# A change to a kernel

A Trainium2 kernel in raw Bass for eight cores. Each change is traced through the code before it is run; then its result is given, and at the end why.

## The inputs

From the reference program:

~~~python
kernel_name = 'mk_seq_preln_d1_jaxref_1024_be196f'
def setup_inputs(seed: int = 0):
    np.random.seed(seed)
    _w = jnp.asarray
    def _L0_attn_setup():
        import jax, jax.numpy as jnp
        import numpy as np
        B, T, E = (2, 2048, 1024)
        H, DH = (16, 64)
        DKV = 256
        DR = 32
        def _rope(x):
            d = x.shape[-1]
            t = x.shape[-2]
            half = d // 2
            inv = 1.0 / 10000.0 ** (jnp.arange(half, dtype=jnp.float32) / half)
            ang = jnp.arange(t, dtype=jnp.float32)[:, None] * inv[None, :]
            cos, sin = (jnp.cos(ang), jnp.sin(ang))
            x1, x2 = (x[..., :half], x[..., half:])
            return jnp.concatenate([x1 * cos - x2 * sin, x2 * cos + x1 * sin], axis=-1)
        key = jax.random.key(seed)
        ks = jax.random.split(key, 9)
        s = 0.02
        return {'x': jax.random.normal(ks[0], (B, T, E), dtype=jnp.float32), 'Wq': jax.random.normal(ks[1], (E, H * DH), dtype=jnp.float32) * s, 'Wqr': jax.random.normal(ks[2], (E, H * DR), dtype=jnp.float32) * s, 'Wkr': jax.random.normal(ks[3], (E, DR), dtype=jnp.float32) * s, 'Wkvd': jax.random.normal(ks[4], (E, DKV), dtype=jnp.float32) * s, 'Wku': jax.random.normal(ks[5], (DKV, H * DH), dtype=jnp.float32) * s, 'Wvu': jax.random.normal(ks[6], (DKV, H * DH), dtype=jnp.float32) * s, 'Wo': jax.random.normal(ks[7], (E, E), dtype=jnp.float32) * s, 'lobo_log': jnp.zeros((H,), dtype=jnp.float32)}
    _L0_attn_in = _L0_attn_setup()
    def _L0_ffn_setup():
        import jax, jax.numpy as jnp
        import numpy as np
        HIDDEN = 1024
        INNER = 4096
        def _weight_quant(w):
            scale = 1.0 / jnp.clip(jnp.mean(jnp.abs(w)), 1e-05)
            wq = jnp.clip(jnp.round(w * scale), -1.0, 1.0) / scale
            return w + jax.lax.stop_gradient(wq - w)
        def _act_quant(x):
            scale = 127.0 / jnp.clip(jnp.max(jnp.abs(x), axis=-1, keepdims=True), 1e-05)
            xq = jnp.clip(jnp.round(x * scale), -128.0, 127.0) / scale
            return x + jax.lax.stop_gradient(xq - x)
        def _bitlinear(x, w):
            return jnp.einsum('bsi,oi->bso', _act_quant(x), _weight_quant(w))
        key = jax.random.key(seed)
        k0, k1, k2, k3 = jax.random.split(key, 4)
        x = jax.random.normal(k0, (4, 2048, HIDDEN), dtype=jnp.float32)
        w_gate = jax.random.normal(k1, (INNER, HIDDEN), dtype=jnp.float32) / np.sqrt(HIDDEN)
        w_up = jax.random.normal(k2, (INNER, HIDDEN), dtype=jnp.float32) / np.sqrt(HIDDEN)
        w_down = jax.random.normal(k3, (HIDDEN, INNER), dtype=jnp.float32) / np.sqrt(INNER)
        return {'x': x, 'w_gate': w_gate, 'w_up': w_up, 'w_down': w_down}
    _L0_ffn_in = _L0_ffn_setup()
    _d = {
        "L0_attn_x": _L0_attn_in["x"],
        "L0_attn_Wq": _L0_attn_in["Wq"],
        "L0_attn_Wqr": _L0_attn_in["Wqr"],
        "L0_attn_Wkr": _L0_attn_in["Wkr"],
        "L0_attn_Wkvd": _L0_attn_in["Wkvd"],
        "L0_attn_Wku": _L0_attn_in["Wku"],
        "L0_attn_Wvu": _L0_attn_in["Wvu"],
        "L0_attn_Wo": _L0_attn_in["Wo"],
        "L0_attn_lobo_log": _L0_attn_in["lobo_log"],
        "L0_ffn_w_gate": _L0_ffn_in["w_gate"],
        "L0_ffn_w_up": _L0_ffn_in["w_up"],
        "L0_ffn_w_down": _L0_ffn_in["w_down"],
    }
    _x0 = _d["L0_attn_x"]
    _d["L0_attn_x"] = jax.random.normal(jax.random.fold_in(jax.random.key(seed), 1), (16, 2048, 1024), dtype=_x0.dtype)
    del _x0
    return _d
~~~

## The kernel

This version passes the check below. Parts that the changes do not touch are left out, as marked.

~~~python
import math
from contextlib import ExitStack
import numpy as np
import ml_dtypes
import concourse.bass as bass
import concourse.mybir as mybir
from concourse.bass_utils import run_bass_kernel_spmd
F32 = mybir.dt.float32
BF16 = mybir.dt.bfloat16
FP8 = mybir.dt.float8e4
U32 = mybir.dt.uint32
AF = mybir.ActivationFunctionType
# ... lines 13 to 16 left out
T = 2048
E = 1024
H, DH, DR, DKV = 16, 64, 32, 256
INNER = 4096
NST = 16
NTILE = SEQ * NST
NPAIR = H // 2
# ... lines 24 to 27 left out
def host_constants():
# ... lines 29 to 39 left out
    c["c_tabq"] = np.concatenate(
        [np.full((DH, T), SCALE), cos * SCALE, sin * SCALE],
        axis=0).astype(np.float32)
    c["c_tabk"] = np.concatenate(
# ... lines 44 to 46 left out
def build_program():
# ... lines 48 to 51 left out
    def din(name, shape, dtype):
        d[name] = nc.dram_tensor(name, shape, dtype, kind="ExternalInput").ap()
    def dscr(name, shape, dtype):
        return nc.dram_tensor(name, shape, dtype, kind="Internal").ap()
    din("x", [SEQ, T, E], F32)
    din("wqp", [E, NPAIR * 256], F32)
    din("wkr2", [E, 128], F32)
    din("wkvd", [E, DKV], F32)
    din("wku", [DKV, E], F32)
    din("wvu", [DKV, E], F32)
    din("wo", [E, E], F32)
    din("lobo8", [128, 1], F32)
    din("wgT", [E, INNER], F32)
    din("wuT", [E, INNER], F32)
    din("wdT", [INNER, E], F32)
# ... lines 67 to 69 left out
    din("c_tabq", [128, T], F32)
    din("c_tabk", [128, 2 * T], F32)
    out_d = nc.dram_tensor("out", [SEQ, T, E], F32, kind="ExternalOutput").ap()
# ... lines 73 to 76 left out
    wo_scr = dscr("wo_scr", [128, 8 * E], BF16)
    def sb(name, shape, dtype, scope=ctx):
        return scope.enter_context(nc.sbuf_tensor(name, shape, dtype))
    def pst(name, shape, dtype, scope=ctx):
        return scope.enter_context(nc.psum_tensor(name, shape, dtype))
    def sem(name):
        return ctx.enter_context(nc.semaphore(name))
    def sems(name, n):
        return [sem("%s%d" % (name, b)) for b in range(n)]
    def need(eng, s, n):
        if n > 0:
            eng.wait_ge(s, n)
    class Own:
        def __init__(self, name):
            self.s = sem(name)
# ... lines 92 to 98 left out
    vown = Own("vector_done")
# ... lines 100 to 110 left out
    epsc = sb("epsc", [128, 1], F32)
# ... lines 112 to 114 left out
    const_in = sem("const_in")
    lobo_exp = sem("lobo_exp")
    with nc.Block() as blk:
        @blk.sync
        def _(sync):
            for name, buf in (("c_ident", c_ident), ("c_mask", c_mask),
                              ("c_onesf", c_onesf), ("lobo8", lb8)):
                sync.dma_start(out=buf[:], in_=d[name]).then_inc(const_in, 16)
# ... lines 123 to 129 left out
        def _(vector):
            vown.count(vector.memset(epsc[:], EPS))
# ... lines 132 to 134 left out
    dn_in, dn_rec, dn_out = sems("dn_in", 2), sem("dn_rec"), sem("dn_out")
    def sums_load(sync, s):
        need(sync, dn_out, 16 * s)
        for eo in range(2):
            sync.dma_start(
                out=dn[eo][:],
                in_=den_scr[s, :, 2 * eo:2 * eo + 2, :].rearrange(
                    "p h (c t) -> p (h c) t", c=8)).then_inc(dn_in[eo], 16)
# ... lines 143 to 161 left out
    V = sb("V", [128, NST * E], BF16, att)
    latT = sb("latT", [128, 2 * T], BF16, att)
    wkvd = sb("wkvd_bf", [128, 8 * DKV], BF16, att)
    wku = sb("wku_bf", [128, 2 * E], BF16, att)
    wvu = sb("wvu_bf", [128, 2 * E], BF16, att)
    wkr2 = sb("wkr2_bf", [128, 8 * 128], BF16, att)
    wq32 = sb("wq32", [128, 8 * 256], F32, att)
    wqb = [sb("wqb%d" % b, [128, 8 * 256], BF16, att) for b in range(2)]
# ... lines 170 to 173 left out
    tabq = sb("tabq", [128, T], F32, att)
    qtmp = [sb("qtmp%d" % b, [128, 512], F32, att) for b in range(2)]
    qswp = sb("qswp", [128, 512], F32, att)
# ... lines 177 to 188 stand in the diff
    a_v_ps, a_v = sem("a_v_ps"), sem("a_v")
    q_ps, q_tm, q_ev = sem("q_ps"), sem("q_times_table"), sem("q_evicted")
    k_ps, k_ev = sem("k_ps"), sem("k_evicted")
    wq_in, wq_bf = sem("wq_in"), sem("wq_bf16")
    w_row, w_sum, w_mean = sem("w_row"), sem("w_sum"), sem("w_mean")
    def q_matmul(tensor, ps, P, hd, c, k):
        a = 256 * k + 128 * hd
        return tensor.matmul(
            out=ps, lhsT=wqb[P % 2][:, a:a + 128],
            rhs=hT[:, T * k + 512 * c:T * k + 512 * (c + 1)],
            start=(k == 0), stop=(k == 7))
    def k_matmul(tensor, ps, p, hd, c, k):
        a = E * k + 64 * (2 * p + hd)
        return tensor.matmul(
            out=ps, lhsT=wku[:, a:a + 64],
            rhs=latT[:, T * k + 512 * c:T * k + 512 * (c + 1)],
            start=(k == 0), stop=(k == 1))
    def q_times_table(vector, ps, m, c):
        vector.wait_ge(q_ps, m + 1)
        need(vector, q_ev, m - 1)
        vector.tensor_tensor(qtmp[m % 2][:], ps,
                             tabq[:, 512 * c:512 * (c + 1)],
                             ALU.mult).then_inc(q_tm, 1)
    def q_evict(gpsimd, m, P, hd, c):
        q, tq = QT[P % 2][hd], qtmp[m % 2]
        cols = slice(512 * c, 512 * (c + 1))
        gpsimd.wait_ge(q_tm, m + 1)
# ... lines 216 to 224 left out
    def k_evict(scalar, ps, P, hd, c):
        scalar.copy(out=KT[P % 2][hd][0:64, 512 * c:512 * (c + 1)],
                    in_=ps).then_inc(k_ev, 1)
    def load_wq(sync, P):
        p = P % NPAIR
        sync.dma_start(
            out=wq32[:].rearrange("p (k n) -> p k n", k=8),
            in_=d["wqp"].rearrange("(k p) n -> p k n", p=128)[
# ... lines 233 to 239 stand in the diff
        bst = sb("bst%d" % s, [128, 2 * 12], F32, sc)
        mv = sb("mv%d" % s, [128, 2 * NST], F32, sc)
        sd = sb("sd%d" % s, [128, NST], F32, sc)
        rs = sb("rs%d" % s, [128, NST], F32, sc)
# ... lines 244 to 349 stand in the diff
                        in_=bst[:, 12 * (i % 2):12 * (i % 2) + 12]).then_inc(
                            a_st, 1)
                def hidden(i):
                    I = NST * s + i
                    vector.wait_ge(a_std, I + 1)
                    vown.count(vector.reciprocal(rs[:, i:i + 1],
                                                 sd[:, i:i + 1]))
# ... lines 357 to 363 stand in the diff
                def rope(c):
                    g = 4 * s + c
                    if c == 0:
                        vector.wait_ge(a_w_in[5], 16 * (s + 1))
                    vector.wait_ge(a_kr_ps, g + 1)
                    vown.count(vector.tensor_tensor(
                        kra[64:96, :], S[64:96, 1024:1536],
                        tabk[64:96, 512 * c:512 * (c + 1)], ALU.mult))
                    vector.tensor_tensor(
                        krb[64:96, :], S[64:96, 1536:2048],
                        tabk[64:96, T + 512 * c:T + 512 * (c + 1)],
                        ALU.mult).then_inc(a_kr, 1)
                    vown.settle(vector)
                    vector.wait_ge(a_kr, g + 1)
                    vector.tensor_tensor(
                        KT[0][0][64:96, 512 * c:512 * (c + 1)],
                        kra[64:96, :], krb[64:96, :],
                        ALU.add).then_inc(a_krd, 1)
                    vector.wait_ge(a_krd, g + 1)
                    for b, h in ((0, 1), (1, 0), (1, 1)):
                        vown.count(vector.tensor_copy(
                            out=KT[b][h][64:96, 512 * c:512 * (c + 1)],
                            in_=KT[0][0][64:96, 512 * c:512 * (c + 1)]))
                if s == 0:
                    for b in range(2):
                        for h in range(2):
                            vown.count(vector.memset(KT[b][h][96:128, :],
                                                     0.0))
                            vown.settle(vector)
# ... lines 393 to 411 stand in the diff
                        vector.tensor_reduce(
                            out=prow[:, wi:wi + 1],
                            in_=accb[:, 32 * wi:32 * wi + 32], axis=AX.X,
                            op=ALU.add).then_inc(w_row, 1)
                    vector.wait_ge(w_sum, 1)
                    vown.count(vector.tensor_scalar(
                        out=mw[:, 0:3], in0=S[:, 0:3],
                        scalar1=1.0 / (INNER * E), scalar2=EPS, op0=ALU.mult,
                        op1=ALU.max))
                    vown.settle(vector)
                    vector.reciprocal(sw[:, 0:3], mw[:, 0:3]).then_inc(
# ... lines 423 to 460 stand in the diff
                    g = 4 * s + c
# ... lines 462 to 468 stand in the diff
                            mm = tensor.matmul(
                                out=S[:, 512 * m:512 * (m + 1)],
                                lhsT=wkvd[:, DKV * k + 128 * m:
                                          DKV * k + 128 * (m + 1)],
                                rhs=hT[:, T * k + 512 * c:
# ... lines 474 to 479 stand in the diff
                            mm = tensor.matmul(
                                out=S[64:96, 1024 + 512 * m:
                                      1536 + 512 * m],
                                lhsT=wkr2[:, 128 * k + 64 * m:
                                          128 * k + 64 * m + 32],
                                rhs=hT[:, T * k + 512 * c:
# ... lines 486 to 493 stand in the diff
                                mm = tensor.matmul(
                                    out=S[:, 2048 + 512 * n:
                                          2048 + 512 * (n + 1)],
                                    lhsT=latT[:, T * k + 128 * i:
                                              T * k + 128 * i + 128],
                                    rhs=wvu[:, E * k + 512 * n:
# ... lines 500 to 516 stand in the diff
                                  rhs=prow[:, 0:3], start=True,
                                  stop=True).then_inc(w_sum, 1)
        sc.close()
    NPT = 44
    LE, LX, LP, LT = 26, 18, 48, 6
    NMAIN = 80 * NPAIR
    NSTEP = NMAIN + LP + 42
# ... lines 524 to 527 left out
    e_pos = {item: n for n, item in enumerate(e_items)}
# ... lines 529 to 540 left out
    p_pos = {item: n for n, item in enumerate(p_items)}
# ... lines 542 to 547 left out
    def stream(x, lag, count=NMAIN):
        return divmod(x - lag, 80) if 0 <= x - lag < count else None
    m_ps, m_max = sem("m_ps"), sem("m_max")
    m_nm, m_split, m_tp, m_row = (sem("m_negmax"), sem("m_split"),
                                  sem("m_transposed"), sem("m_row"))
    e_ps, e_exp = sem("e_ps"), sem("e_exp")
    p_done = sem("p_done")
    u_sb, u_out = sem("u_sb"), sems("u_out", 2)
    d_sb, d_out = sem("d_sb"), sems("d_out", 2)
    w_in, w_abs = sems("w_in", 4), sem("w_abs")
    t_in, t_c, t_q, t_out = (sems("t_in", 4), sem("t_c"), sem("t_q"),
                             sems("t_out", 3))
    def weight_piece(c):
        wi, a = divmod(c, 32)
        w = d[("wgT", "wuT", "wdT")[wi]]
        k, off = divmod(1024 * a, w.shape[1])
        return w.rearrange("(k p) n -> p k n", p=128)[:, k, off:off + 1024]
    piece_at = {8 + 20 * c // 3: c for c in range(96)}
    def stage_attention(s):
        sc = ExitStack()
        PT = sb("PT%d" % s, [128, NPT * 512], BF16, sc)
        nmx = [sb("nmx%d_%d" % (s, b), [128, 16], F32, sc) for b in range(2)]
        nm = [sb("nm%d_%d" % (s, b), [128, 4], F32, sc) for b in range(2)]
        nmr = sb("nmr%d" % s, [128, 4], F32, sc)
        msp = [sb("msp%d_%d" % (s, b), [128, 128], BF16, sc)
               for b in range(2)]
        uS = [sb("uS%d_%d" % (s, b), [128, 512], F32, sc) for b in range(2)]
        dS = [sb("dS%d_%d" % (s, b), [128, 512], F32, sc) for b in range(2)]
# ... lines 576 to 581 stand in the diff
            n = (80 * p + e_pos[(Q, hd, j)]) % NPT
            return PT[:, 512 * n + off:512 * (n + 1)]
        def projected(x, lag):
            at = stream(x, lag, NMAIN - 80)
# ... lines 586 to 588 left out
        with nc.Block() as blk:
            @blk.sync
            def _(sync):
                def load_weights(c):
                    if s == 0:
                        need(sync, w_abs, c - 3)
                    else:
                        need(sync, t_q, c - 3)
# ... lines 597 to 601 left out
                for x in range(NSTEP):
                    if x in piece_at and piece_at[x] + 2 < 96:
                        load_weights(piece_at[x] + 2)
                    p, pos = divmod(x, 80)
                    if pos == 20 and p < NPAIR - 2:
# ... lines 607 to 612 stand in the diff
                        B = 4 * (NPAIR * s + p) + Q
                        sync.wait_ge(d_sb, B + 1)
                        sync.dma_start(
# ... lines 616 to 625 left out
                    if s == 1 and x - 5 in piece_at:
                        c = piece_at[x - 5]
                        wi, a = divmod(c, 32)
                        sync.wait_ge(t_q, c + 1)
                        sync.dma_start(
                            out=w8_scr[wi, :, 1024 * a:1024 * (a + 1)],
                            in_=w8[c % 3][:]).then_inc(t_out[c % 3], 16)
# ... lines 633 to 639 stand in the diff
            def _(tensor):
                def row_scores(n, P, Q, hd, t, c):
                    w = 512 if c < Q else 128 * (t + 1)
                    i = 4 * Q + t
                    if c == 0 and t == 0:
                        tensor.wait_ge(q_ev, 8 * P + 2 * Q + hd + 1)
                        tensor.wait_ge(k_ev, 8 * P + 2 * Q + hd + 1)
                    need(tensor, m_max, n - 1)
                    mm = tensor.matmul(
# ... lines 649 to 652 left out
                    if c == Q:
                        mm = tensor.matmul(
                            out=bank(n % 2, w, w - 128), lhsT=c_ident[:],
                            rhs=c_mask[:], start=False, stop=True)
                    mm.then_inc(m_ps, 1)
                def key_scores(n, P, Q, hd, j):
# ... lines 659 to 661 left out
                    need(tensor, e_exp, n - 1)
                    mm = tensor.matmul(
# ... lines 664 to 667 left out
                    if j >= 4 * Q:
                        mm = tensor.matmul(
# ... lines 670 to 672 left out
                    mm.then_inc(e_ps, 1)
                def project(P, m, k):
                    c, hd = divmod(m, 2)
                    if k < 2:
                        if k == 0:
                            tensor.wait_ge(k_ev, 8 * P + m)
                        mm = k_matmul(tensor, S[0:64, 2048:2560], P % NPAIR,
                                      hd, c, k)
                        if k == 1:
                            mm.then_inc(k_ps, 1)
                    else:
                        if k == 2:
                            tensor.wait_ge(wq_bf, P + 1)
                            tensor.wait_ge(q_tm, 8 * P + m)
                        mm = q_matmul(tensor, bank(5), P, hd, c, k - 2)
                        if k == 9:
                            mm.then_inc(q_ps, 1)
                def product(p, Q, j):
                    B = 4 * (NPAIR * s + p) + Q
                    off = max(0, 128 * (j - 4 * Q))
                    tensor.wait_ge(
                        e_exp, NMAIN * s + 80 * p + e_pos[(Q, 1, j)] + 1)
                    if j == 0:
                        need(tensor, u_sb, B)
                    for hd in range(2):
                        a = E * j + 64 * (2 * p + hd)
                        mm = tensor.matmul(
                            out=S[64 * hd:64 * hd + 64,
# ... lines 701 to 703 left out
                    mm.then_inc(p_done, 1)
                def sums(p, Q, jj):
                    B = 4 * (NPAIR * s + p) + Q
                    tensor.wait_ge(
                        e_exp,
                        NMAIN * s + 80 * p + e_pos[(Q, 1, 2 * jj + 1)] + 1)
                    if jj == 0:
                        need(tensor, d_sb, B)
                    if Q == 0 and jj == 0:
                        for hd in range(2):
                            tensor.matmul(
                                out=S[64 + 32 * hd:96 + 32 * hd,
# ... lines 716 to 718 left out
                    for e in range(2):
                        j = 2 * jj + e
                        off = max(0, 128 * (j - 4 * Q))
                        for hd in range(2):
                            r = 64 * e + 32 * hd
                            mm = tensor.matmul(
                                out=S[r:r + 32, 512 * 7 + off:512 * 8],
# ... lines 726 to 728 left out
                    mm.then_inc(p_done, 1)
                def transposed_maxima(U):
                    tensor.wait_ge(m_split, U + 1)
                    need(tensor, m_row, U)
                    for t in range(4):
                        mm = tensor.matmul(
                            out=S[96:128, 2048 + 128 * t:2176 + 128 * t],
                            lhsT=msp[U % 2][:, 32 * t:32 * t + 32],
                            rhs=c_ident[:], start=True, stop=True)
                    mm.then_inc(m_tp, 1)
                for x in range(NSTEP):
                    at = stream(x, 0)
                    if at:
                        row_scores(NMAIN * s + x, NPAIR * s + at[0],
                                   *m_items[at[1]])
                    at = stream(x, LE)
                    if at:
                        key_scores(NMAIN * s + x - LE, NPAIR * s + at[0],
# ... lines 747 to 763 left out
            def _(vector):
                def maximum(n, P, Q, hd, t, c):
# ... lines 766 to 768 left out
                    if t == 0 and c == 0:
                        need(vector, m_nm, U - 1)
                        need(vector, m_split, U - 1)
# ... lines 772 to 783 left out
                for x in range(NSTEP):
                    at = stream(x, 0)
                    if at:
                        maximum(NMAIN * s + x, NPAIR * s + at[0],
                                *m_items[at[1]])
                    at = stream(x, LT + 1)
                    if at and at[1] in unit_end:
                        P = NPAIR * s + at[0]
                        Q, hd = unit_end[at[1]]
                        vector.wait_ge(m_tp, 8 * P + 2 * Q + hd + 1)
                        vector.tensor_copy(
                            out=QT[P % 2][hd][96:128, 512 * Q:512 * (Q + 1)],
                            in_=S[96:128, 2048:2560]).then_inc(m_row, 1)
                    at = projected(x, LX + 1)
                    if at and at[2] == 9:
                        q_times_table(vector, bank(5), 8 * at[0] + at[1],
                                      at[1] // 2)
                    at = stream(x, LP + 1)
                    if at and at[1] in product_end:
# ... lines 803 to 807 left out
                        need(vector, u_out[B % 2], 16 * (B // 2))
# ... lines 809 to 811 left out
            def _(scalar):
                def exponential(n, p, Q, hd, j):
                    off = max(0, 128 * (j - 4 * Q))
                    old = 80 * p + e_pos[(Q, hd, j)] - NPT
                    if old >= 0:
                        op, pos = divmod(old, 80)
# ... lines 818 to 826 left out
                for x in range(NSTEP):
                    at = stream(x, LE)
                    if at:
                        exponential(NMAIN * s + x - LE, at[0],
                                    *e_items[at[1]])
                    at = projected(x, LX + 2)
                    if at and at[2] == 1:
                        P, m, _ = at
                        scalar.wait_ge(k_ps, 8 * P + m + 1)
                        k_evict(scalar, S[0:64, 2048:2560], P, m % 2, m // 2)
                    at = stream(x, LP + 1)
                    if at and at[1] in sums_end:
# ... lines 839 to 843 left out
                        need(scalar, d_out[B % 2], 16 * (B // 2))
# ... lines 845 to 852 left out
                    if s == 1 and x - 3 in piece_at:
                        c = piece_at[x - 3]
                        scalar.wait_ge(t_c, c + 1)
                        need(scalar, t_out[c % 3], 16 * (c // 3))
                        scalar.activation(
                            out=w8[c % 3][:], in_=wr[c % 4][:], func=AF.Sign,
                            bias=negmagic[:, 0:1],
                            saturate=False).then_inc(t_q, 1)
            @blk.gpsimd
            def _(gpsimd):
# ... lines 863 to 866 left out
                def split(U):
# ... lines 868 to 871 left out
                    need(gpsimd, m_tp, U - 1)
# ... lines 873 to 877 left out
                    gown.settle(gpsimd)
                    gown.count(gpsimd.tensor_copy(out=m3[:, :, 1:2], in_=r3))
                    gown.settle(gpsimd)
# ... lines 881 to 887 stand in the diff
                        Q, hd = unit_end[at[1]]
                        split(8 * (NPAIR * s + at[0]) + 2 * Q + hd)
                        splits += 1
                    at = projected(x, LX + 2)
                    if at and at[2] == 9:
                        P, m, _ = at
# ... lines 894 to 899 stand in the diff
                        P = NPAIR * s + p + 2
                        gpsimd.wait_ge(wq_in, 16 * (P + 1))
                        need(gpsimd, q_ps, 8 * (P - 1))
# ... lines 903 to 908 stand in the diff
                        gpsimd.tensor_scalar(
                            out=wr[c % 4][:], in0=wr[c % 4][:],
                            scalar1=sw[:, c // 32:c // 32 + 1], scalar2=MAGIC,
                            op0=ALU.mult, op1=ALU.add).then_inc(t_c, 1)
                        rounded += 1
        sc.close()
# ... lines 915 to 919 left out
    f_w_in, f_wo_in = sems("f_w_in", 12), sem("f_wo_in")
    f_u_in, f_x_in = sems("f_u_in", 2), sems("f_x_in", 2)
    f_ra_in, f_rb_in, f_aT = sems("f_ra_in", 2), sems("f_rb_in", 2), sem("f_aT")
    f_o_ps, f_x2, f_h2 = sem("f_o_ps"), sem("f_x2"), sem("f_h2")
    f_xq, f_xqT = sem("f_xq"), sems("f_xqT", 2)
    f_g_ps, f_u_ps, f_d_ps = sem("f_g_ps"), sem("f_u_ps"), sem("f_d_ps")
    f_gate, f_gup, f_q, f_gT = (sem("f_gate"), sem("f_gup"), sem("f_gupq"),
                                sem("f_gT"))
    f_o, f_out = sem("f_o"), sems("f_out", 2)
    f_var, f_std = sem("f_var"), sem("f_std")
    w8g = sb("w8g", [128, 8 * INNER], FP8, ffn)
    w8u = sb("w8u", [128, 8 * INNER], FP8, ffn)
    w8d = sb("w8d", [128, 32 * E], FP8, ffn)
    wosb = sb("wosb", [128, 8 * E], BF16, ffn)
    aT = [sb("aT%d" % b, [128, E], BF16, ffn) for b in range(2)]
    uT = [sb("uT%d" % b, [128, E], F32, ffn) for b in range(2)]
    rT = [sb("rT%d" % b, [128, E], F32, ffn) for b in range(2)]
    xb = [sb("fx%d" % b, [128, E], F32, ffn) for b in range(2)]
    x2 = [sb("x2_%d" % b, [128, E], F32, ffn) for b in range(3)]
    h2 = sb("h2", [128, E], F32, ffn)
    xq = sb("xq", [128, E], BF16, ffn)
    xqT = [sb("xqT%d" % b, [128, E], BF16, ffn) for b in range(2)]
# ... lines 942 to 945 left out
    osb = [sb("osb%d" % b, [128, E], F32, ffn) for b in range(2)]
# ... lines 947 to 956 left out
    with nc.Block() as blk:
        @blk.sync
        def _(sync):
            def load_tile(t):
                s, i = divmod(t, NST)
                cols = slice(128 * i, 128 * i + 128)
                need(sync, f_aT, t - 1)
# ... lines 964 to 976 left out
                need(sync, f_x2, t - 1)
                sync.dma_start(out=xb[t % 2][:],
                               in_=d["x"][s, 128 * i:128 * i + 128, :]
                               ).then_inc(f_x_in[t % 2], 16)
            def transpose_xq(t):
                sync.wait_ge(f_xq, t + 1)
                need(sync, f_u_ps, 4 * (t - 1))
# ... lines 984 to 986 left out
            def store(t):
                s, i = divmod(t, NST)
# ... lines 989 to 992 left out
            sync.dma_start(out=wosb[:], in_=wo_scr).then_inc(f_wo_in, 16)
            load_tile(1)
            sums_load(sync, 1)
# ... lines 996 to 1009 left out
            for t in range(NTILE):
# ... lines 1011 to 1018 left out
                need(sync, f_d_ps, t)
                for Q in range(4):
                    sync.wait_ge(f_q, 4 * t + Q + 1)
                    need(sync, f_gT, 16 * (4 * t + Q))
# ... lines 1023 to 1032 left out
        def _(tensor):
            def project(t):
                tensor.wait_ge(f_aT, t + 1)
                need(tensor, f_x2, t)
                for k in range(8):
                    for n in range(2):
                        mm = tensor.matmul(
                            out=psO[:, 512 * n:512 * (n + 1)],
                            lhsT=aT[t % 2][:, 128 * k:128 * k + 128],
                            rhs=wosb[:, E * k + 512 * n:E * k + 512 * (n + 1)],
                            start=(k == 0), stop=(k == 7))
                mm.then_inc(f_o_ps, 1)
            tensor.wait_ge(f_wo_in, 16)
            project(0)
            for t in range(NTILE + 1):
                if t < NTILE:
                    tensor.wait_ge(f_xqT[t % 2], 16 * (t // 2 + 1))
                    for Q in range(4):
                        u = 4 * t + Q
                        for x, ps, wsb, free, done in (
# ... lines 1053 to 1056 left out
                            need(tensor, free, u)
                            for k in range(8):
                                for n in range(2):
                                    a = INNER * k + 1024 * Q + 512 * n
                                    mm = tensor.matmul(
# ... lines 1062 to 1066 left out
                            mm.then_inc(done, 1)
                        if Q == 1 and t + 1 < NTILE:
                            project(t + 1)
                if t > 0:
# ... lines 1071 to 1074 left out
                    need(tensor, f_o, t - 1)
                    for k in range(32):
                        for n in range(2):
                            a = E * k + 512 * n
                            mm = tensor.matmul(
# ... lines 1080 to 1083 left out
                    mm.then_inc(f_d_ps, 1)
        @blk.gpsimd
        def _(gpsimd):
            for t in range(NTILE):
# ... lines 1088 to 1090 left out
                need(gpsimd, f_o_ps, t - 1)
# ... lines 1092 to 1094 left out
        def _(scalar):
            def root(t):
                scalar.wait_ge(f_var, t + 1)
                scalar.activation(out=fmv[:, 3:4], in_=fmv[:, 1:2],
                                  func=AF.Sqrt, bias=epsc[:, 0:1]).then_inc(
                                      f_std, 1)
            root(0)
            for t in range(NTILE):
                for Q in range(4):
                    if Q == 2 and t + 1 < NTILE:
                        root(t + 1)
                    u = 4 * t + Q
                    scalar.wait_ge(f_g_ps, u + 1)
                    need(scalar, f_gup, u - 1)
# ... lines 1109 to 1112 left out
        def _(vector):
            def hidden(t):
# ... lines 1115 to 1117 left out
                vector.tensor_tensor(x2t[:], psO[:], xb[t % 2][:],
# ... lines 1119 to 1260 left out
~~~

## The check

Each version is built for the chip and then run in the instruction-level simulator with its race detector on. The run must end, and the outputs must be finite and agree with the reference within bounds. A version can fail by a data race, a semaphore race, a deadlock, NaN or inf, wrong values, a read of memory that it has not written, or a refusal by the build. The simulator fills memory that was never written with NaN and refuses most reads of bytes that still belong to an earlier tile.

## Change 1, to the kernel above

~~~diff
--- before.py
+++ after.py
@@ -177,12 +177,11 @@
     S = pst("S", [128, 4096], F32, att)
     hT3 = hT[:].rearrange("p (k t) -> p k t", k=8)
     latT3 = latT[:].rearrange("p (k t) -> p k t", k=2)
-    a_x_in, a_st, a_std, a_h = (sems("a_x_in", 3), sem("a_stats"),
+    a_x_in, a_st, a_std, a_h = (sems("a_x_in", 5), sem("a_stats"),
                                 sem("a_std"), sem("a_h"))
     a_hT = sems("a_hT", 2)
     a_w_in, a_w = sems("a_w_in", 6), sem("a_w_bf16")
-    a_wo_in, a_wo, a_wo_out = sems("a_wo_in", 2), sem("a_wo"), sems(
-        "a_wo_out", 2)
+    a_wo_in, a_wo, a_wo_out = sem("a_wo_in"), sem("a_wo"), sem("a_wo_out")
     a_tab, a_kr_out = sem("a_tab_in"), sem("a_kr_out")
     a_lat_ps, a_lat = sem("a_lat_ps"), sem("a_lat")
     a_kr_ps, a_kr, a_krd = sem("a_kr_ps"), sem("a_kr_read"), sem("a_kr_done")
@@ -233,7 +232,7 @@
                 :, :, 256 * p:256 * (p + 1)]).then_inc(wq_in, 16)
     def stage_prologue(s):
         sc = ExitStack()
-        xb = [sb("xb%d_%d" % (s, b), [128, E], F32, sc) for b in range(3)]
+        xb = [sb("xb%d_%d" % (s, b), [128, E], F32, sc) for b in range(5)]
         hb = [sb("hb%d_%d" % (s, b), [128, E], BF16, sc) for b in range(2)]
         tabk = sb("tabk%d" % s, [128, 2 * T], F32, sc)
         kra, krb = qtmp
@@ -244,106 +243,97 @@
         if s == 0:
             w32 = [sb("w32_%d" % b, [128, 2048], F32, sc) for b in range(3)]
             wr32 = sb("wr32", [128, 1024], F32, sc)
-            wo32 = [wr32, sb("wo32", [128, E], F32, sc)]
-            wob = [sb("wob_%d" % b, [128, E], BF16, sc) for b in range(2)]
         P0 = NPAIR * s
         with nc.Block() as blk:
             @blk.sync
             def _(sync):
                 def load_x(i):
                     sync.dma_start(
-                        out=xb[i % 3][:],
+                        out=xb[i % 5][:],
                         in_=d["x"][s, 128 * i:128 * i + 128, :]).then_inc(
-                            a_x_in[i % 3], 16)
-                for i in range(3):
+                            a_x_in[i % 5], 16)
+                def load_w(b, name, buf):
+                    sync.dma_start(
+                        out=buf[:].rearrange("p (k n) -> p k n",
+                                             n=d[name].shape[1]),
+                        in_=d[name].rearrange("(k p) n -> p k n",
+                                              p=128)).then_inc(a_w_in[b], 16)
+                for i in range(4):
                     load_x(i)
                 if s == 0:
-                    for b, (name, buf) in enumerate(
-                            (("wkvd", w32[0]), ("wvu", w32[1]),
-                             ("wku", w32[2]), ("wkr2", wr32))):
-                        sync.dma_start(
-                            out=buf[:].rearrange(
-                                "p (k n) -> p k n", n=d[name].shape[1]),
-                            in_=d[name].rearrange(
-                                "(k p) n -> p k n", p=128)).then_inc(
-                                    a_w_in[b], 16)
-                    sync.dma_start(out=tabq[:], in_=d["c_tabq"]).then_inc(
-                        a_tab, 16)
-                sync.dma_start(out=tabk[:], in_=d["c_tabk"]).then_inc(
-                    a_w_in[5], 16)
-                load_wq(sync, P0)
+                    load_w(0, "wkvd", w32[0])
+                load_x(4)
                 if s == 1:
-                    sums_load(sync, 0)
+                    load_wq(sync, P0)
                 for i in range(NST):
                     I = NST * s + i
                     sync.wait_ge(a_h, I + 1)
-                    if i + 3 < NST:
-                        load_x(i + 3)
                     need(sync, a_hT[i % 2], 16 * (I // 2))
                     sync.dma_start_transpose(
                         out=hT3[:, :, 128 * i:128 * i + 128],
                         in_=hb[i % 2][:]).then_inc(a_hT[i % 2], 16)
-                    if i == 4:
+                    if i + 5 < NST:
+                        load_x(i + 5)
+                    if s == 0 and i == 0:
+                        load_w(1, "wkr2", wr32)
+                        load_wq(sync, P0)
+                    if s == 0 and i == 1:
+                        load_w(2, "wvu", w32[1])
+                        load_w(3, "wku", w32[2])
+                    if i == 2:
+                        sync.dma_start(
+                            out=tabk[64:96, :],
+                            in_=d["c_tabk"][64:96, :]).then_inc(a_w_in[5], 16)
+                        if s == 0:
+                            sync.dma_start(out=tabq[:],
+                                           in_=d["c_tabq"]).then_inc(a_tab,
+                                                                     16)
+                    if i == 6:
                         sync.wait_ge(wq_bf, P0 + 1)
                         load_wq(sync, P0 + 1)
-                    if s == 0 and 6 <= i < 14:
-                        k = i - 6
-                        if k == 0:
-                            sync.wait_ge(a_w, 4)
-                        need(sync, a_wo, k - 1)
-                        sync.dma_start(
-                            out=wo32[k % 2][:],
-                            in_=d["wo"][128 * k:128 * k + 128, :]).then_inc(
-                                a_wo_in[k % 2], 16)
-                    if s == 0 and 8 <= i:
-                        k = i - 8
-                        sync.wait_ge(a_wo, k + 1)
-                        sync.dma_start(out=wo_scr[:, E * k:E * (k + 1)],
-                                       in_=wob[k % 2][:]).then_inc(
-                                           a_wo_out[k % 2], 16)
-                if s == 0:
-                    for b in range(2):
-                        sync.wait_ge(a_wo_out[b], 16 * 4)
-                else:
+                    if s == 1 and i == 8:
+                        sums_load(sync, 0)
+                if s == 1:
                     sums_store(sync, 0)
             @blk.gpsimd
             def _(gpsimd):
                 if s == 0:
                     for b, (src, dst) in enumerate(
-                            ((w32[0], wkvd), (w32[1], wvu), (w32[2], wku),
-                             (wr32, wkr2))):
+                            ((w32[0], wkvd), (wr32, wkr2))):
                         gpsimd.wait_ge(a_w_in[b], 16)
                         gpsimd.tensor_copy(out=dst[:],
                                            in_=src[:]).then_inc(a_w, 1)
-                for x in range(2):
-                    gpsimd.wait_ge(wq_in, 16 * (P0 + x + 1))
-                    gpsimd.tensor_copy(out=wqb[x][:],
-                                       in_=wq32[:]).then_inc(wq_bf, 1)
+                gpsimd.wait_ge(wq_in, 16 * (P0 + 1))
+                gpsimd.tensor_copy(out=wqb[0][:], in_=wq32[:]).then_inc(
+                    wq_bf, 1)
                 if s == 0:
-                    for k in range(8):
-                        gpsimd.wait_ge(a_wo_in[k % 2], 16 * (k // 2 + 1))
-                        need(gpsimd, a_wo_out[k % 2], 16 * (k // 2))
-                        gpsimd.tensor_copy(out=wob[k % 2][:],
-                                           in_=wo32[k % 2][:]).then_inc(
-                                               a_wo, 1)
-                gpsimd.wait_ge(wq_bf, P0 + 2)
-                if s == 0:
-                    gpsimd.wait_ge(a_wo, 8)
+                    for b, (src, dst) in enumerate(
+                            ((w32[1], wvu), (w32[2], wku))):
+                        gpsimd.wait_ge(a_w_in[b + 2], 16)
+                        gpsimd.tensor_copy(out=dst[:],
+                                           in_=src[:]).then_inc(a_w, 1)
+                    gpsimd.wait_ge(a_w, 4)
+                gpsimd.wait_ge(wq_bf, P0 + 1)
                 for m in range(8):
                     c, hd = divmod(m, 2)
+                    if m == 4:
+                        gpsimd.wait_ge(wq_in, 16 * (P0 + 2))
+                        gpsimd.tensor_copy(out=wqb[1][:],
+                                           in_=wq32[:]).then_inc(wq_bf, 1)
+                        gpsimd.wait_ge(wq_bf, P0 + 2)
                     q_evict(gpsimd, 8 * P0 + m, P0, hd, c)
             @blk.vector
             def _(vector):
                 def stats(i):
                     I = NST * s + i
-                    vector.wait_ge(a_x_in[i % 3],
-                                   16 * ((6 if i % 3 == 0 else 5) * s
-                                         + i // 3 + 1))
+                    vector.wait_ge(a_x_in[i % 5],
+                                   16 * ((4 if i % 5 == 0 else 3) * s
+                                         + i // 5 + 1))
                     for f in range(2):
                         vown.count(vector.bn_stats(
                             out=bst[:, 12 * (i % 2) + 6 * f:
                                     12 * (i % 2) + 6 * f + 6],
-                            in_=xb[i % 3][:, 512 * f:512 * (f + 1)]))
+                            in_=xb[i % 5][:, 512 * f:512 * (f + 1)]))
                     vown.settle(vector)
                     vector.bn_aggr(
                         out=mv[:, 2 * i:2 * i + 2],
@@ -357,7 +347,7 @@
                     vown.settle(vector)
                     need(vector, a_hT[i % 2], 16 * (I // 2))
                     vector.tensor_scalar(
-                        out=hb[i % 2][:], in0=xb[i % 3][:],
+                        out=hb[i % 2][:], in0=xb[i % 5][:],
                         scalar1=mv[:, 2 * i:2 * i + 1],
                         scalar2=rs[:, i:i + 1], op0=ALU.subtract,
                         op1=ALU.mult).then_inc(a_h, 1)
@@ -393,19 +383,20 @@
                             vown.count(vector.memset(KT[b][h][96:99, :],
                                                      1.0))
                 stats(0)
+                def projected_q(c):
+                    if s == 0 and c == 0:
+                        vector.wait_ge(a_tab, 16)
+                    for m in (2 * c, 2 * c + 1):
+                        q_times_table(vector, S[:, 3584:4096], 8 * P0 + m, c)
                 for i in range(1, NST):
                     stats(i)
                     hidden(i - 1)
-                    if i in (8, 12):
-                        rope(i // 4 - 2)
+                    if i in (7, 11, 15):
+                        rope((i - 7) // 4)
+                        projected_q((i - 7) // 4)
                 hidden(NST - 1)
-                for c in (2, 3):
-                    rope(c)
-                if s == 0:
-                    vector.wait_ge(a_tab, 16)
-                for m in range(8):
-                    c, hd = divmod(m, 2)
-                    q_times_table(vector, S[:, 3584:4096], 8 * P0 + m, c)
+                rope(3)
+                projected_q(3)
                 if s == 1:
                     sums_invert(vector, 0)
                     for wi in range(3):
@@ -423,38 +414,35 @@
                         w_mean, 1)
             @blk.scalar
             def _(scalar):
-                def roots(c):
-                    for i in range(4 * c, 4 * c + 4):
-                        scalar.wait_ge(a_st, NST * s + i + 1)
-                        scalar.activation(
-                            out=sd[:, i:i + 1], in_=mv[:, 2 * i + 1:2 * i + 2],
-                            func=AF.Sqrt, bias=epsc[:, 0:1]).then_inc(
-                                a_std, 1)
-                def evict(c):
-                    g = 4 * s + c
-                    scalar.wait_ge(a_lat_ps, g + 1)
+                def root(i):
+                    scalar.wait_ge(a_st, NST * s + i + 1)
+                    scalar.activation(
+                        out=sd[:, i:i + 1], in_=mv[:, 2 * i + 1:2 * i + 2],
+                        func=AF.Sqrt, bias=epsc[:, 0:1]).then_inc(a_std, 1)
+                def key(m):
+                    c, hd = divmod(m, 2)
+                    scalar.wait_ge(k_ps, 8 * P0 + m + 1)
+                    k_evict(scalar, S[0:64, 3072:3584], P0, hd, c)
+                if s == 0:
+                    scalar.wait_ge(vown.s, 1)
+                for i in range(7):
+                    root(i)
+                for c in range(4):
+                    scalar.wait_ge(a_lat_ps, 4 * s + c + 1)
                     scalar.copy(
                         out=latT3[:, :, 512 * c:512 * (c + 1)],
                         in_=S[:, 0:1024].rearrange("p (k t) -> p k t", k=2)
                     ).then_inc(a_lat, 1)
-                    for i in range(4 * c, 4 * c + 4):
+                    for n in range(4):
+                        i = 4 * c + n
+                        if i + 7 < NST:
+                            root(i + 7)
                         scalar.wait_ge(a_v_ps, NST * s + i + 1)
                         scalar.copy(out=V[:, E * i:E * (i + 1)],
                                     in_=S[:, 2048:3072]).then_inc(a_v, 1)
-                if s == 0:
-                    scalar.wait_ge(vown.s, 1)
-                roots(0)
-                roots(1)
-                evict(0)
-                roots(2)
-                evict(1)
-                roots(3)
-                evict(2)
-                evict(3)
-                for m in range(8):
-                    c, hd = divmod(m, 2)
-                    scalar.wait_ge(k_ps, 8 * P0 + m + 1)
-                    k_evict(scalar, S[0:64, 3072:3584], P0, hd, c)
+                        if n == 1:
+                            key(2 * c)
+                    key(2 * c + 1)
             @blk.tensor
             def _(tensor):
                 for c in range(4):
@@ -462,7 +450,7 @@
                     for b in range(2):
                         tensor.wait_ge(a_hT[b], 16 * (8 * s + 2 * c + 2))
                     if s == 0 and c == 0:
-                        tensor.wait_ge(a_w, 4)
+                        tensor.wait_ge(a_w, 1)
                     need(tensor, a_lat, g)
                     for m in range(2):
                         for k in range(8):
@@ -474,6 +462,8 @@
                                        T * k + 512 * (c + 1)],
                                 start=(k == 0), stop=(k == 7))
                     mm.then_inc(a_lat_ps, 1)
+                    if s == 0 and c == 0:
+                        tensor.wait_ge(a_w, 2)
                     need(tensor, a_kr, g)
                     for m in range(2):
                         for k in range(8):
@@ -486,8 +476,24 @@
                                        T * k + 512 * (c + 1)],
                                 start=(k == 0), stop=(k == 7))
                     mm.then_inc(a_kr_ps, 1)
+                    def query(m):
+                        tensor.wait_ge(wq_bf, P0 + 1)
+                        need(tensor, q_tm, 8 * P0 + m)
+                        for k in range(8):
+                            mm = q_matmul(tensor, S[:, 3584:4096], P0, m % 2,
+                                          c, k)
+                        mm.then_inc(q_ps, 1)
+                    def key(m):
+                        need(tensor, k_ev, 8 * P0 + m)
+                        for k in range(2):
+                            mm = k_matmul(tensor, S[0:64, 3072:3584], 0,
+                                          m % 2, c, k)
+                        mm.then_inc(k_ps, 1)
+                    query(2 * c)
                     tensor.wait_ge(a_lat, g + 1)
                     for i in range(4 * c, 4 * c + 4):
+                        if s == 0 and i == 0:
+                            tensor.wait_ge(a_w, 4)
                         need(tensor, a_v, NST * s + i)
                         for k in range(2):
                             for n in range(2):
@@ -500,17 +506,10 @@
                                             E * k + 512 * (n + 1)],
                                     start=(k == 0), stop=(k == 1))
                         mm.then_inc(a_v_ps, 1)
-                tensor.wait_ge(wq_bf, P0 + 1)
-                for m in range(8):
-                    c, hd = divmod(m, 2)
-                    need(tensor, k_ev, 8 * P0 + m)
-                    for k in range(2):
-                        mm = k_matmul(tensor, S[0:64, 3072:3584], 0, hd, c, k)
-                    mm.then_inc(k_ps, 1)
-                    need(tensor, q_tm, 8 * P0 + m)
-                    for k in range(8):
-                        mm = q_matmul(tensor, S[:, 3584:4096], P0, hd, c, k)
-                    mm.then_inc(q_ps, 1)
+                        if i % 4 == 1:
+                            key(2 * c)
+                            query(2 * c + 1)
+                    key(2 * c + 1)
                 if s == 1:
                     tensor.wait_ge(w_row, 3)
                     tensor.matmul(out=S[:, 0:3], lhsT=c_onesf[:],
@@ -576,6 +575,9 @@
         wr = [sb("wr%d_%d" % (s, b), [128, 1024], F32, sc) for b in range(4)]
         if s == 1:
             w8 = [sb("w8o%d" % b, [128, 1024], FP8, sc) for b in range(3)]
+        else:
+            wo32 = sb("wo32", [128, 512], F32, sc)
+            wob = sb("wob", [128, 512], BF16, sc)
         def bank(b, w=512, off=0):
             return S[:, 512 * b + off:512 * b + w]
         def pt(p, Q, hd, j, off=0):
@@ -607,6 +609,19 @@
                         P = NPAIR * s + p + 2
                         sync.wait_ge(wq_bf, P)
                         load_wq(sync, P)
+                    if s == 0 and x < NMAIN and x % 40 == 10:
+                        w = x // 40
+                        need(sync, a_wo, w)
+                        sync.dma_start(
+                            out=wo32[:],
+                            in_=d["wo"][128 * p:128 * p + 128,
+                                        512 * (w % 2):512 * (w % 2 + 1)]
+                        ).then_inc(a_wo_in, 16)
+                    if s == 0 and x < NMAIN and x % 40 == 30:
+                        w = x // 40
+                        sync.wait_ge(a_wo, w + 1)
+                        sync.dma_start(out=wo_scr[:, 512 * w:512 * (w + 1)],
+                                       in_=wob[:]).then_inc(a_wo_out, 16)
                     at = stream(x, LP + 2)
                     if at and at[1] in sums_end:
                         p, Q = at[0], sums_end[at[1]]
@@ -633,7 +648,9 @@
                 for b in range(2):
                     sync.wait_ge(u_out[b], 16 * 2 * NPAIR * (s + 1))
                     sync.wait_ge(d_out[b], 16 * 2 * NPAIR * (s + 1))
-                if s == 1:
+                if s == 0:
+                    sync.wait_ge(a_wo_out, 16 * 16)
+                else:
                     for b in range(3):
                         sync.wait_ge(t_out[b], 16 * 32)
             @blk.tensor
@@ -881,7 +898,7 @@
                     gpsimd.tensor_tensor(m3[:, :, 2:3], r3, m3[:, :, 1:2],
                                          ALU.subtract).then_inc(m_split, 1)
                 splits, casts = 8 * NPAIR * s, min(NPAIR * s + 2, 16)
-                rounded = 0
+                rounded, wos = 0, 0
                 for x in range(NSTEP):
                     at = stream(x, 1)
                     if at and at[1] in unit_end:
@@ -894,6 +911,7 @@
                         gpsimd.wait_ge(m_split, splits)
                         gpsimd.wait_ge(wq_bf, casts)
                         need(gpsimd, t_c, rounded)
+                        need(gpsimd, a_wo, wos)
                         q_evict(gpsimd, 8 * P + m, P, m % 2, m // 2)
                     p, pos = divmod(x, 80)
                     if pos == 40 and p < NPAIR - 2:
@@ -903,6 +921,12 @@
                         gpsimd.tensor_copy(out=wqb[P % 2][:],
                                            in_=wq32[:]).then_inc(wq_bf, 1)
                         casts += 1
+                    if s == 0 and x < NMAIN and x % 40 == 22:
+                        gpsimd.wait_ge(a_wo_in, 16 * (x // 40 + 1))
+                        need(gpsimd, a_wo_out, 16 * (x // 40))
+                        gpsimd.tensor_copy(out=wob[:],
+                                           in_=wo32[:]).then_inc(a_wo, 1)
+                        wos += 1
                     if s == 1 and x in piece_at:
                         c = piece_at[x]
                         gpsimd.wait_ge(t_in[c % 4], 16 * (c // 4 + 1))
~~~

### Trace

1. The hunks in order.
 - `a_x_in` goes from 3 to 5 semaphores; `a_wo_in` and `a_wo_out` become single semaphores.
 - `xb` goes from 3 to 5 buffers. `wo32` and `wob` leave the prologue. `kra, krb = qtmp` stands as context.
 - Sync queue: x loads run 5 deep, the weights come in another order (wkvd 0, wkr2 1, wvu 2, wku 3), `tabk` loads only rows 64:96, and `load_wq` and `sums_load` move.
 - GpSimd: two weight casts, wqb[0], two more casts, then `q_evict` with the wqb[1] cast at m == 4.
 - Vector: modulo 5 in `stats` and `hidden`; `rope(c)` at i = 7, 11, 15 and the end, each followed by the new `projected_q(c)`.
 - Scalar: roots, latent, V and key evictions interleaved. Tensor: `query` and `key` moved into the chunk loop.
 - Attention 0: wo is converted in 16 halves with `wo32`, `wob`, `a_wo*`.

2. x buffers. Does the count in `stats` match? Slot 0 takes tiles 0, 5, 10, 15, which is 4 loads; the others take 3. For s = 1, i = 5: 16*(4+1+1) = 96, which is 4 loads of s = 0 and the second of s = 1. Slot 1, i = 11: 16*(3+2+1). `load_x(i + 5)` follows `sync.wait_ge(a_h, I + 1)`, so `hidden(i)` has read the slot. This agrees.

3. Weights. wkvd goes to w32[0], wkr2 to wr32, and wvu, wku to w32[1], w32[2]. Tensor waits `a_w` 1 before wkvd, 2 before wkr2, 4 before wvu at i == 0; wku is first used in `key(0)` after that. Since the same GpSimd casts increment `a_w` as a count, do in-order completions matter? ScalarE, VectorE and GpSimdE queues are described as strict FIFO in the Trainium skill, although GpSimd's eight cores are not ordered against one another. An increment fires once all eight are done with that instruction, and each core takes instructions in order, so count n implies the first n are done.

4. `tabk`. Rows outside 64:96 are now unwritten. `rope` reads only `tabk[64:96, ...]`, both halves, after `a_w_in[5]` at 16*(s+1). Closed. `tabq` is waited on by `a_tab` at s == 0, c == 0.

5. Is there a cycle in the interleaving? First trip: scalar does root(0..6), so `hidden(6)` at vector i = 7 passes. `rope(0)` needs `a_kr_ps` 1, which needs tiles 0 to 3. `projected_q(0)` m = 0 needs query(0), issued before V. m = 1 needs query(1), after V(0), V(1) and key(0). V(1) needs `a_v` 1: scalar does the latent copy, root(7) (stats(7) was issued before the rope), then V(0). Scalar root(8) waits for stats(8), which follows m = 1; query(1) needs `q_tm` 1 only, and key(0) needs no eviction. So m = 1 completes and root(8) proceeds.
 Middle trip at i = 11: `hidden(10)` needs root(10), done at c = 0, n = 3. Root(12) at c = 1, n = 1 waits behind `projected_q(1)`, whose query(3) needs V(5) computed, hence V(4) evicted at n = 0, which needs root(11) and stats(11), issued before rope(1). At i = 15 root(14) came in c = 1, n = 3, and c = 2, n = 0 asks root(15), with stats(15) before rope(2). No cycle.
 The sync wait at i == 6 for `wq_bf` P0+1 hangs only on early GpSimd casts. The GpSimd wait at m == 4 for the second `wq_in` hangs on that load. No cycle there either.

6. PSUM banks: latent 0 and 1, kr 2 and 3, V 4 and 5, key 6, query 7. Each has its own release: `a_lat`, `a_kr`, `a_v`, `k_ev`, `q_tm`. query(m) waits `need(tensor, q_tm, 8 * P0 + m)`, so bank 7 is read before it is rewritten. No conflict is seen.

7. The rope temporaries. `kra, krb = qtmp`, so `kra` is qtmp[0] and `krb` is qtmp[1]. Before, all four ropes preceded every `q_times_table` in the block. Now the vector order is rope(0), m = 0, m = 1, stats and hidden, rope(1), m = 2, m = 3, and so on. Does anything hold rope(1) until GpSimd has read qtmp[0] and qtmp[1]?
 - m = 0 writes qtmp[0] and m = 1 writes qtmp[1], each incrementing `q_tm`. GpSimd's `q_evict` waits `gpsimd.wait_ge(q_tm, m + 1)` and works on `tq = qtmp[m % 2]`. Its body is left out, but `tabq` holds cos and sin in rows 64:128, and QT's rotary rows can come only from those rows of tq; the guard `need(vector, q_ev, m - 1)` before rewriting a qtmp says the same.
 - rope(1) writes `kra[64:96, :]` and `krb[64:96, :]`. Its waits are `a_kr_ps` g+1, `a_kr`, `a_krd` and vector's own count.

8. Could a transitive order exist? `a_kr_ps` 2 comes from tensor, which by then has waited `a_hT`, `a_w`, `a_lat`, `a_kr`, `q_tm`, `wq_bf` P0+1, `a_v`, `k_ev`. None is produced by `q_evict`. Its query(0) and query(1) wait `q_tm`, a vector increment, not `q_ev`. Stats(8..11) and hidden(7..10) wait on x loads, `a_std` and `a_hT`. Sync waits `a_h`, `a_hT` and, at i = 6, `wq_bf` P0+1, which GpSimd raised before its first eviction. `wq_bf` P0+2 comes after m = 3, but the only later waits on it in this block are GpSimd's. For `projected_q(0)`, `need(vector, q_ev, m - 1)` asks -1 and 0, so nothing. Vector thus reaches rope(1) with no dependence on evictions 0 and 1.
 - Second trip: m = 2 asks `q_ev` 1, m = 3 asks 2. rope(2) may overwrite qtmp while evictions 2 and 3 are outstanding. rope(3) repeats it for 4 and 5, where GpSimd has the wqb[1] cast just ahead of eviction 4.
 So a VectorE write of partitions 64:96 is unordered with GpSimd reads of the same bytes. The time between them, four tiles of statistics, is no order.

9. Remaining places. Attention 0: w = x // 40 runs 0 to 15 and p = w // 2, so `wo_scr` column 512*w holds row block p, half w % 2. Load waits `a_wo` w, cast waits `a_wo_in` and `a_wo_out`, store waits `a_wo` w+1, and the final wait is 256. Consistent. Space in attention 0 gains 2 KiB + 1 KiB, the same as the three 1 KiB `w8` buffers in attention 1. The prologue of s = 0 gains 8 KiB and loses 8 KiB.

10. Weighing. Counts, banks, space and progress hold. One fault remains: rope(1)'s writes into qtmp through `kra` and `krb` against `q_evict`'s reads for m = 0 and 1, with no wait on `q_ev`. It is unordered on every schedule, first in stage 0, so the race detector should report it before any value is compared.

Verdict before the run: it fails with a data race (chance of passing: 5 in 100).

### Result

The version failed with a data race.

~~~text
RaceCondition: Single-core race (core 0)
WRITE(qtmp0) without proper synchronization with prior op READ(qtmp0) which is Pool instruction #12, but this WRITE is only synchronized with Pool instructions through #9.
Prior Instruction I-168 :  PL TensorTensor out=[dt.bfloat16@QT00_set+131072:[[2048, 32], [1, 512]]] in=[dt.float32@qtmp0_set+32768:[[512, 32], [1, 512]], dt.float32@qswp_set+32768:[[512, 32], [1, 512]]] op=AluOpType.add  update:S[q_evicted]++1
Current Instruction I-373 : DVE TensorTensor out=[dt.float32@qtmp0_set+32768:[[512, 32], [1, 512]]] in=[dt.float32@S_set+263168:[[4096, 32], [1, 512]], dt.float32@tabk0_set+262656:[[4096, 32], [1, 512]]] op=AluOpType.mult  update:S[vector_done]++1
~~~

## Trying a fix

Steps 7 and 8 found this. I-373 is rope(1)'s product into `kra`: tabk0 column 512, partitions 64:96 of qtmp0. I-168 is Pool #12, the `q_evicted` addition of eviction 0. The repair needs `q_ev` 8 * P0 + 2 * c before rope(c), covering `krb` too.

~~~diff
--- before.py
+++ after.py
@@ -357,4 +357,5 @@
                         vector.wait_ge(a_w_in[5], 16 * (s + 1))
                     vector.wait_ge(a_kr_ps, g + 1)
+                    need(vector, q_ev, 8 * P0 + 2 * c)
                     vown.count(vector.tensor_tensor(
                         kra[64:96, :], S[64:96, 1024:1536],
~~~

Rope(c) now waits for evictions 0 to 2c - 1, the readers of both temporaries. At c = 0 the count is 0 or 64, already reached. The new risk is a cycle: evictions 4 and 5 stand behind the wqb[1] cast, whose load is issued at i == 6 and needs only hidden(6) and earlier casts, all before rope(3). No space changes. A fault hidden behind this one, perhaps in the moved wo conversion, remains the main doubt. Chance of passing: 88 in 100.

The patched version passed the check.

The run confirms that the count on `q_ev` ends the reported race and that no cycle or hidden fault shows; the patched version was not run on a chip. The patch cures the fault. It gives up the overlap of the rope products with outstanding evictions, and holds the `kra` product for eviction 2c - 1 too, though that one reads `qtmp[1]`. The five `xb` buffers and the interleaving stay.

## Why change 1 failed

Rule (the Trainium skill's architecture page): engines run in parallel and synchronise only through semaphores, and unsynced access to the same memory is a real hazard. The passing kernel aliased the buffers too, but there all four ropes preceded every `q_times_table` of the block, and the block's end closed the evictions before the next stage's ropes. A chip could compute query rows from rope's product (not run).

The trace in hindsight. The verdict before the run was right, by the real cause. Steps 7 and 8 decided it: the alias, the new Vector order, and the walk through the waits that bring no `q_ev`.

These counts hold on a recount: 4 loads of slot 0, 96 for s = 1, i = 5; roots 10, 11, 12, 14 and 15 at the stated places; 3 KiB in attention 0; 8 KiB against 8 KiB in the prologue.

Step 7 inferred the read of rows 64:96, which stands in left-out lines of `q_evict`, from `tabq` and the `q_ev` guard; the message confirms that inference for `qtmp0`. Step 8's races at `rope(2)` and `rope(3)` follow from the same code, and so does the `krb` half, but the message names only `qtmp0` and its second-chunk write. The patched version orders all of them and passes, which agrees with steps 5 and 9 on progress and the wo conversion.

To carry over. When a change interleaves two phases that used to run one after the other, list the scratch buffers they share under different names, and check that each new overwrite is ordered, directly or through other waits, after the other engine's last read, counting what the waits ask for in the first trips.
